# A change to a kernel

A Trainium2 kernel in Tile for eight cores. Each change is traced through the code before it is run; then its result is given, and at the end why.

## The inputs

From the reference program:

~~~python
kernel_name = 'mk_pixart_resid_d1_seqx_r4_f05788'
~~~

The reference program's inputs, by name, type and shape, before any split over the cores:

~~~text
x: bfloat16 [2, 1024, 256]
cond_1024: bfloat16 [2, 256]
ctx_1024: bfloat16 [2, 154, 256]
L0_xcond_q_mu: bfloat16 [1, 1, 256]
L0_xcond_q_logsig: bfloat16 [1, 1, 256]
L0_xcond_lnkv_g: bfloat16 [256]
L0_xcond_lnkv_b: bfloat16 [256]
L0_xcond_lnq_g: bfloat16 [256]
L0_xcond_lnq_b: bfloat16 [256]
L0_xcond_lnm_g: bfloat16 [256]
L0_xcond_lnm_b: bfloat16 [256]
L0_xcond_lnp_g: bfloat16 [256]
L0_xcond_lnp_b: bfloat16 [256]
L0_xcond_wk: bfloat16 [256, 256]
L0_xcond_bk: bfloat16 [256]
L0_xcond_wv: bfloat16 [256, 256]
L0_xcond_bv: bfloat16 [256]
L0_xcond_wq: bfloat16 [256, 256]
L0_xcond_bq: bfloat16 [256]
L0_xcond_wu: bfloat16 [256, 256]
L0_xcond_bu: bfloat16 [256]
L0_xcond_w1: bfloat16 [256, 256]
L0_xcond_b1: bfloat16 [256]
L0_xcond_w2: bfloat16 [256, 256]
L0_xcond_b2: bfloat16 [256]
L0_ffn_gate_w: bfloat16 [32, 256]
L0_ffn_gate_bias: bfloat16 [32]
L0_ffn_w_gate: bfloat16 [32, 128, 256]
L0_ffn_w_up: bfloat16 [32, 128, 256]
L0_ffn_w_down: bfloat16 [32, 256, 128]
L0_ffn_sh_gate: bfloat16 [256, 256]
L0_ffn_sh_up: bfloat16 [256, 256]
L0_ffn_sh_down: bfloat16 [256, 256]
~~~

## The kernel

This version passes the check below.

~~~python
import numpy as np
import concourse.bass as bass
from concourse import mybir
from concourse.masks import make_identity
BF = mybir.dt.bfloat16
F32 = mybir.dt.float32
FR = mybir.dt.float32r
AF = mybir.ActivationFunctionType
OP = mybir.AluOpType
AX = mybir.AxisListType
ALL = [list(range(8))]
NP = 77
LNEXP, GELU = "natural_log_exp_and_others", "gelu_and_others"
def input_shard_spec():
    e = ("core_a", "core_b", "hbm")
    return {
        "x": ("core_a", ("core_b", "hbm"), None),
        "cond_1024": ("core_a", None),
        "ctx_1024": ("core_a", None, None),
        "L0_ffn_w_gate": (e, None, None),
        "L0_ffn_w_up": (e, None, None),
        "L0_ffn_w_down": (e, None, None),
    }
def kernel(tc, ins, outs):
    nc = tc.nc
    V, A, G, T, S = nc.vector, nc.scalar, nc.gpsimd, nc.tensor, nc.sync
    out = outs[0]
    X = lambda n: ins["L0_xcond_" + n].ap()
    W = lambda n: ins["L0_ffn_" + n].ap()
    with tc.sbuf_pool(name="per", bufs=1) as P, tc.sbuf_pool(name="wk", bufs=2) as K, \
            tc.psum_pool(name="ps", bufs=2) as Q:
        every = [P.tile([128, 8, 768], BF, name=f"every{e}") for e in range(4)]
        stx = [P.tile([128, 8, 4], F32, name=f"stx{t}") for t in range(3)]
        yall = [P.tile([128, 8, 256], BF, name=f"yall{j}") for j in range(2)]
        with tc.collective(replica_groups=ALL, sems=9,
                           shared_outs=[t[:] for t in every + stx + yall]) as cc:
            ET = mybir.EngineType
            with tc.manual_schedule(engines={ET.Activation}):
                with tc.manual_schedule(engines={ET.PE, ET.DVE, ET.Pool}):
                    r = body(tc, nc, V, A, G, T, S, ins, out, X, W, P, K, Q, every, stx, yall, cc)
                ffn(tc, nc, V, A, G, T, S, out, P, K, every, yall, cc, *r)
def body(tc, nc, V, A, G, T, S, ins, out, X, W, P, K, Q, every, stx, yall, cc):
    pid = V.partition_id()
    off = nc.s_assert_le((pid >> 2) << 2, 4)
    def bank(tag, shape, dt=F32):
        return Q.tile(shape, dt, tag=tag, name=tag)
    raw = {}
    def vec(eng, t, i, n):
        eng.dma_start(out=t[i:i + 1, :], in_=X(n).unsqueeze(0))
    def mat(eng, name, src):
        t = P.tile([128, 2, 256], BF, name="raw_" + name)
        eng.dma_start(out=t[:], in_=src.rearrange("(c p) j -> p c j", p=128))
        raw[name] = t
    def bcast(eng, name, src):
        t = P.tile([128, src.shape[-1]], BF, name="bc_" + name)
        eng.dma_start(out=t[:], in_=src.partition_broadcast(128))
        return t
    ctx = P.tile([NP, 2, 256], BF, name="ctx")
    S.dma_start(out=ctx[:], in_=ins["ctx_1024"].ap()[0].rearrange("(p j) d -> p j d", j=2))
    x = P.tile([128, 2, 256], BF, name="x")
    A.dma_start(out=x[:], in_=ins["x"].ap()[0].rearrange("(p j) d -> p j d", j=2))
    VN = [["lnkv_g", "lnkv_b"], ["bk", "bv"], ["lnm_g", "lnm_b", "b1"]]
    vecs = [P.tile([len(v), 256], BF, name=f"vecs{i}") for i, v in enumerate(VN)]
    for i, n in enumerate(VN[0]):
        vec(S, vecs[0], i, n)
    ls_b = bcast(S, "ls", X("q_logsig")[0, 0])
    mat(S, "wk", X("wk"))
    mat(S, "wq", X("wq"))
    mu_b = bcast(S, "mu", X("q_mu")[0, 0])
    for i, n in enumerate(VN[1]):
        vec(S, vecs[1], i, n)
    lq_b = bcast(S, "lq", X("lnq_g"))
    mat(S, "wv", X("wv"))
    mat(S, "wu", X("wu"))
    idf = P.tile([128, 128], F32, name="idf")
    make_identity(nc, idf[:])
    for i, n in enumerate(VN[2]):
        vec(G, vecs[2], i, n)
    rows = P.tile([3, 256], BF, name="rows")
    G.dma_start(out=rows[0:1], in_=X("bu").unsqueeze(0))
    G.dma_start(out=rows[1:2], in_=X("b2").unsqueeze(0))
    G.dma_start(out=rows[2:3], in_=ins["cond_1024"].ap())
    mat(S, "w1", X("w1"))
    mat(S, "w2", X("w2"))
    wnat = P.tile([128, 4, 768], BF, name="wnat")
    S.dma_start(out=wnat[:, :, 0:256], in_=W("w_gate").rearrange("e i h -> i e h"))
    S.dma_start(out=wnat[:, :, 256:512], in_=W("w_up").rearrange("e i h -> i e h"))
    for c in range(2):
        S.dma_start(
            out=wnat[:, :, 512 + c * 128:640 + c * 128],
            in_=W("w_down")[:, c * 128:(c + 1) * 128, :].rearrange("e h i -> h e i"))
    gp_b = bcast(S, "gp", X("lnp_g"))
    bp_b = bcast(S, "bp", X("lnp_b"))
    gwn = P.tile([32, 256], BF, name="gwn")
    S.dma_start(out=gwn[:], in_=W("gate_w"))
    gb_b = bcast(S, "gb", W("gate_bias"))
    mat(S, "shg", W("sh_gate"))
    mat(S, "shu", W("sh_up"))
    mat(S, "shd", W("sh_down"))
    A.preload_act_table_set(LNEXP)
    one77 = P.tile([128, 128], F32, name="one77")
    V.memset(one77[:], 1.0)
    eps77 = P.tile([NP, 128], FR, name="eps77")
    V.tensor_scalar(out=eps77[:], in0=one77[:NP], scalar1=1e-8, scalar2=None, op0=OP.mult)
    mean_r = P.tile([128, 128], FR, name="mean_r")
    V.tensor_scalar(out=mean_r[:], in0=one77[:], scalar1=1.0 / 256, scalar2=None, op0=OP.mult)
    mhalf = P.tile([128, 2], F32, name="mhalf")
    V.memset(mhalf[:], -0.5)
    epst = P.tile([128, 1], F32, name="epst")
    V.memset(epst[:], 1e-5)
    stl = [P.tile([128, 4], F32, name=f"st{t}") for t in range(3)]
    for t in stl:
        V.memset(t[:], 0.0)
    VU = P.tile([NP, 2, 258], FR, name="VU")
    for m in range(2):
        V.tensor_copy(out=VU[:, m, 256:258], in_=one77[:NP, 0:2])
    idb = P.tile([128, 128], BF, name="idb")
    V.tensor_copy(out=idb[:], in_=idf[:])
    sel = P.tile([3, 2], FR, name="sel")
    V.tensor_copy(out=sel[:, 0:1], in_=idf[:3, 0:1])
    V.tensor_tensor(out=sel[:, 1:2], in0=idf[:3, 1:2], in1=idf[:3, 2:3], op=OP.add)
    tie = P.tile([128, 32], F32, name="tie")
    G.iota(tie[:], pattern=[[1, 32]], base=0, channel_multiplier=0, allow_small_or_imprecise_dtypes=True)
    G.tensor_scalar(out=tie[:], in0=tie[:], scalar1=-1e-30, scalar2=None, op0=OP.mult)
    def rsq(src, np_, name, scale=1.0):
        n = src.shape[1]
        l = K.tile([128, n], F32, name=name + "l")
        r = K.tile([128, n], F32, name=name + "r")
        A.activation(out=l[:np_], in_=src, func=AF.Ln, bias=epst[:np_], scale=scale)
        A.activation(out=r[:np_], in_=l[:np_], func=AF.Exp, scale=-0.5)
        return r
    def bn(s, np_, name):
        st = K.tile([128, 6], F32, name=name + "st")
        V.bn_stats(out=st[:np_], in_=s)
        return st
    def agg(st, np_, name):
        mv = K.tile([128, 2], F32, name=name + "mv")
        V.bn_aggr(out=mv[:np_], in_=st[:np_])
        return mv
    def mstat(s, name):
        return agg(bn(s, 128, name), 128, name)
    J = range(2)
    cst = [bn(ctx[:, j], NP, f"lc{j}") for j in J]
    cmv = [agg(cst[j], NP, f"lc{j}") for j in J]
    cr_ = [rsq(cmv[j][:NP, 1:2], NP, f"lc{j}") for j in J]
    E_b = P.tile([128, 256], F32, name="E_b")
    A.activation(out=E_b[:], in_=ls_b[:], func=AF.Exp)
    xst = [bn(x[:, j], 128, f"lx{j}") for j in J]
    zc = [P.tile([NP, 256], F32, name=f"zc{j}") for j in J]
    for j in J:
        V.tensor_scalar(out=zc[j][:], in0=ctx[:, j], scalar1=cmv[j][:NP, 0:1], scalar2=cr_[j][:NP],
                        op0=OP.subtract, op1=OP.mult)
    xmv = [agg(xst[j], 128, f"lx{j}") for j in J]
    xr = [rsq(xmv[j][:, 1:2], 128, f"lx{j}") for j in J]
    wr = {}
    def conv(name):
        t = P.tile([128, 2, 256], FR, name="r_" + name)
        G.tensor_copy(out=t[:], in_=raw[name][:])
        wr[name] = t
    vcol = [P.tile([128, 2, len(v)], F32, name=f"vcol{i}") for i, v in enumerate(VN)]
    def columns(i, tag="O"):
        n = len(VN[i])
        vps = bank(tag, [128, 2, 4], BF)
        for c in range(2):
            T.transpose(vps[:, c, 0:n], vecs[i][:, c * 128:(c + 1) * 128], idb[:n, :n])
        V.tensor_copy(out=vcol[i][:], in_=vps[:, :, 0:n])
    def col(n, c):
        i = [i for i in range(3) if n in VN[i]][0]
        k = VN[i].index(n)
        return vcol[i][:, c, k:k + 1]
    columns(0)
    N2 = 2 * NP
    xps = [bank("B", [128, 2, NP]) for c in range(2)]
    for c in range(2):
        for j in J:
            T.transpose(xps[c][:, j], zc[j][:, c * 128:(c + 1) * 128], idf[:NP, :NP])
    a0 = []
    def scaled(j):
        a = K.tile([128, 256], F32, name=f"a{j}")
        V.scalar_tensor_tensor(out=a[:], in0=x[:, j], scalar=xmv[j][:, 0:1], in1=E_b[:], op0=OP.subtract, op1=OP.mult)
        a0.append(a)
    s = [None, None]
    def slot(j):
        s[j] = K.tile([128, 256], F32, name=f"s{j}")
        V.scalar_tensor_tensor(out=s[j][:], in0=a0[j][:], scalar=xr[j][:], in1=mu_b[:], op0=OP.mult, op1=OP.add)
    scaled(0)
    xinT = P.tile([128, 2, N2], FR, name="xinT")
    V.tensor_scalar(out=xinT[:, 0], in0=xps[0][:].rearrange("p j n -> p (j n)"),
                    scalar1=col("lnkv_g", 0), scalar2=col("lnkv_b", 0), op0=OP.mult, op1=OP.add)
    A.activation(out=xinT[:, 1], in_=xps[1][:].rearrange("p j n -> p (j n)"), func=AF.Identity,
                 scale=col("lnkv_g", 1), bias=col("lnkv_b", 1))
    conv("wk")
    conv("wv")
    scaled(1)
    wqp = bank("C", [128, 2, 256], BF)
    for c in range(2):
        for d in range(2):
            T.transpose(wqp[:, c, d * 128:(d + 1) * 128], raw["wq"][:, d, c * 128:(c + 1) * 128], idb[:])
    columns(1, "A")
    kps = bank("O", [128, 2, N2])
    for o in range(2):
        for c in range(2):
            T.matmul(kps[:, o], lhsT=wr["wk"][:, c, o * 128:(o + 1) * 128], rhs=xinT[:, c],
                     start=(c == 0), stop=(c == 1))
    vT = P.tile([128, 2, N2], FR, name="vT")
    vps = bank("O", [128, 2, N2])
    for o in range(2):
        for c in range(2):
            T.matmul(vps[:, o], lhsT=wr["wv"][:, c, o * 128:(o + 1) * 128], rhs=xinT[:, c],
                     start=(c == 0), stop=(c == 1))
    wqg = P.tile([128, 2, 256], F32, name="wqg")
    wqs = P.tile([128, 2], F32, name="wqs")
    wqT = P.tile([128, 2, 256], FR, name="wqT")
    for c in range(2):
        V.tensor_tensor_reduce(out=wqg[:, c], in0=wqp[:, c], in1=lq_b[:], scale=16.0, scalar=0.0,
                               op0=OP.mult, op1=OP.add, accum_out=wqs[:, c:c + 1])
    V.tensor_scalar(out=wqs[:], in0=wqs[:], scalar1=-1.0 / 256, scalar2=None, op0=OP.mult)
    slot(0)
    kT = P.tile([128, 2, N2], FR, name="kT")
    A.activation(out=kT[:, 0], in_=kps[:, 0], func=AF.Identity, bias=col("bk", 0), scale=1.0)
    V.tensor_scalar(out=kT[:, 1], in0=kps[:, 1], scalar1=col("bk", 1), scalar2=None, op0=OP.add)
    slot(1)
    for c in range(2):
        A.activation(out=wqT[:, c], in_=wqg[:, c], func=AF.Identity, bias=wqs[:, c:c + 1], scale=1.0)
    for o in range(2):
        A.activation(out=vT[:, o], in_=vps[:, o], func=AF.Identity, bias=col("bv", o), scale=1.0)
    class Stage:
        pass
    def stage_a(logits):
        g = Stage()
        g.Rb = K.tile([128, 256], F32, name="Rb")
        g.sT = [K.tile([128, 2, 128], FR, name=f"sT{j}") for j in J]
        g.mvs = [mstat(s[j][:], f"lq{j}") for j in J]
        sp = [flip(bank, T, s[j], idf) for j in J]
        rr = []
        for j in J:
            A.copy(out=g.sT[j][:], in_=sp[j][:])
            if j == 1:
                logits(g, None)
            rr.append(rsq(g.mvs[j][:, 1:2], 128, f"lq{j}"))
        rp = []
        logits(g, [(0, 0), (0, 1)])
        rp.append(spread(bank, T, rr[0], idf))
        logits(g, [(1, 0)])
        rp.append(spread(bank, T, rr[1], idf))
        logits(g, [(1, 1)])
        for j in J:
            A.copy(out=g.Rb[:, j * 128:(j + 1) * 128], in_=rp[j][:])
        return g
    Am = P.tile([128, 2, N2], FR, name="Am")
    def amat(g, l):
        if l is not None:
            return
        aps = [bank("C", [128, N2]) for o in range(2)]
        for o in range(2):
            for c in range(2):
                T.matmul(aps[o][:], lhsT=wqT[:, c, o * 128:(o + 1) * 128], rhs=kT[:, c], start=(c == 0), stop=(c == 1))
        V.tensor_copy(out=Am[:, 0], in_=aps[0][:])
        A.copy(out=Am[:, 1], in_=aps[1][:])
        columns(2)
    ga = stage_a(amat)
    def center(dst, src, np_, name, eng):
        mv = agg(bn(src, np_, name), np_, name)
        eng.tensor_scalar(out=dst, in0=src, scalar1=mv[:np_, 0:1], scalar2=None, op0=OP.subtract)
    w1g = P.tile([128, 2, 256], FR, name="w1g")
    b1p = P.tile([128, 2], F32, name="b1p")
    wuc = P.tile([128, 2, 256], FR, name="wuc")
    w2c = P.tile([128, 2, 256], FR, name="w2c")
    crow = P.tile([3, 256], FR, name="crow")
    for c in range(2):
        center(wuc[:, c], raw["wu"][:, c], 128, f"wu{c}", G)
    w1u = P.tile([128, 2, 256], FR, name="w1u")
    lmb = P.tile([128, 2], BF, name="lmb")
    V.tensor_copy(out=lmb[:], in_=vcol[2][:, :, 1])
    for c in range(2):
        A.activation(out=w1u[:, c], in_=raw["w1"][:, c], func=AF.Copy, scale=col("lnm_g", c))
    def prep_mid():
        mp = bank("A", [128, 256])
        for c in range(2):
            T.matmul(mp[:], lhsT=mean_r[:], rhs=w1u[:, c], start=(c == 0), stop=(c == 1))
        bps = bank("A", [128, 2])
        for o in range(2):
            for c in range(2):
                T.matmul(bps[:, o:o + 1], lhsT=raw["w1"][:, c, o * 128:(o + 1) * 128], rhs=lmb[:, c:c + 1],
                         start=(c == 0), stop=(c == 1))
        pss = []
        for m in range(2):
            pss.append(bank("O", [NP, 256]))
            for c in range(2):
                T.matmul(pss[m][:], lhsT=vT[:, c, m * NP:(m + 1) * NP], rhs=wuc[:, c], start=(c == 0), stop=False)
        center(crow[:], rows[:], 3, "cr", V)
        for m in range(2):
            T.matmul(pss[m][:], lhsT=sel[:, 0:1].to_broadcast([3, NP]), rhs=crow[:], start=False, stop=True)
        for m in range(2):
            A.copy(out=VU[:, m, 0:256], in_=pss[m][:])
        for c in range(2):
            V.tensor_tensor(out=w1g[:, c], in0=w1u[:, c], in1=mp[:], op=OP.subtract)
        V.tensor_tensor(out=b1p[:], in0=bps[:], in1=vcol[2][:, :, 2], op=OP.add)
    def prep_late():
        for c in range(2):
            center(w2c[:, c], raw["w2"][:, c], 128, f"w2{c}", G)
    sh = P.tile([128, 3, 2, 256], BF, name="sh")
    gwT = P.tile([128, 2, 32], BF, name="gwT")
    Bx = [P.tile([128, 256], F32, name=f"Bx{j}") for j in range(2)]
    def expert_in(e):
        tp = bank("O", [128, 768], BF)
        for b in range(6):
            T.transpose(tp[:, b * 128:(b + 1) * 128], wnat[:, e, b * 128:(b + 1) * 128], idb[:])
        return tp
    def expert_out(e, tp):
        mine = P.tile([128, 768], BF, name=f"mine{e}")
        A.copy(out=mine[:], in_=tp[:])
        cc.remote_dma_broadcast_einops(every[e][:], mine[:], remote_sem=cc.sems[e], repeat="R p f -> S p R f")
        cc.wait_inc(cc.sems[e], 16, acquire=[every[e][:]])
    def shared_in(i):
        tp = bank("O", [128, 2, 256], BF)
        for c in range(2):
            for o in range(2):
                T.transpose(tp[:, c, o * 128:(o + 1) * 128], raw[["shg", "shu", "shd"][i]][:, o, c * 128:(c + 1) * 128],
                            idb[:])
        return tp
    def shared_out(i, tp):
        A.copy(out=sh[:, i], in_=tp[:])
    def gate_in():
        gps = bank("O", [128, 2, 32], BF)
        for c in range(2):
            T.transpose(gps[:, c], gwn[:, c * 128:(c + 1) * 128], idb[:32, :32])
        return gps
    def warm(n):
        ps = bank("A", [128, 512])
        for _ in range(n):
            T.matmul(ps[:], lhsT=idb[:], rhs=raw["wk"][:].rearrange("p c j -> p (c j)"), start=True, stop=True)
    def attention():
        for t in range(3):
            nms = []
            lg = [bank("B", [NP, 256]) for m in range(2)]
            def logits(g, l):
                for j, m in l or []:
                    for c in range(2):
                        T.matmul(lg[m][:, j * 128:(j + 1) * 128], lhsT=Am[:, c, m * NP:(m + 1) * NP],
                                 rhs=g.sT[j][:, c], start=(c == 0), stop=(c == 1))
            if t == 0:
                g, _ = ga, logits(ga, [(0, 0), (1, 0), (0, 1), (1, 1)])
            else:
                g = stage_a(logits)
            Rb, mvs = g.Rb, g.mvs
            if t == 1:
                for j in J:
                    G.tensor_tensor(out=Bx[j][:], in0=x[:, j], in1=bp_b[:], op=OP.add)
            st = stl[t]
            e = K.tile([NP, 2, 256], FR, name="e")
            ls = K.tile([NP, 2, 256], F32, name="ls")
            nm = K.tile([NP, 2], F32, name="nm")
            for m in range(2):
                V.tensor_tensor_reduce(out=ls[:, m], in0=lg[m][:], in1=Rb[:NP], scale=1.0, scalar=-3.0e38,
                                       op0=OP.mult, op1=OP.max, accum_out=nm[:, m:m + 1])
                V.tensor_scalar(out=st[:NP, m:m + 1], in0=nm[:, m:m + 1], scalar1=-1.0, scalar2=None, op0=OP.mult)
                A.activation(out=e[:, m], in_=ls[:, m], func=AF.Exp, bias=st[:NP, m:m + 1], scale=1.0,
                             accum_out=st[:NP, 2 + m:3 + m])
            if t == 0:
                prep_mid()
            cc.remote_dma_broadcast_einops(stx[t][:], st[:], remote_sem=cc.sems[4 + t], repeat="R p f -> S p R f")
            cc.wait_inc(cc.sems[4 + t], 16, acquire=[stx[t][:]])
            up = [bank("C", [128, 258]) for j in J]
            for j in J:
                for m in range(2):
                    T.matmul(up[j][:], lhsT=eps77[:], rhs=VU[:, m], start=(m == 0), stop=False)
            ti = [expert_in(2 * t), expert_in(2 * t + 1)] if t < 2 else [shared_in(0), shared_in(1)]
            if t:
                warm(6)
            for j in J:
                n_ = K.tile([128, 1], F32, name=f"nms{j}")
                V.tensor_scalar(out=n_[:], in0=mvs[j][:, 0:1], scalar1=-1.0, scalar2=None, op0=OP.mult)
                nms.append((n_, mvs[j]))
            if t == 2:
                shared_out(0, ti[0])
            elif t:
                expert_out(2 * t, ti[0])
            grp = stx[t][:NP, bass.ds(off, 4), :]
            d = K.tile([NP, 2, 4], F32, name="d")
            for c in range(2):
                V.tensor_scalar(out=d[:, c], in0=grp[:, :, c], scalar1=st[:NP, c:c + 1], scalar2=-80.0,
                                op0=OP.subtract, op1=OP.max)
            w = K.tile([NP, 2, 4], F32, name="w")
            A.activation(out=w[:], in_=d[:], func=AF.Exp, scale=-1.0)
            if t == 2:
                shared_out(1, ti[1])
                t2 = shared_in(2)
                shared_out(2, t2)
                t3 = gate_in()
                A.copy(out=gwT[:], in_=t3[:])
            else:
                if t == 0:
                    expert_out(0, ti[0])
                expert_out(2 * t + 1, ti[1])
            ws = K.tile([NP, 2, 4], F32, name="ws")
            Ss = K.tile([NP, 2], F32, name="Ss")
            for c in range(2):
                V.scalar_tensor_tensor(out=ws[:, c], in0=w[:, c], scalar=1.0, in1=grp[:, :, 2 + c],
                                       op0=OP.mult, op1=OP.mult, accum_out=Ss[:, c:c + 1])
            V.reciprocal(out=Ss[:], in_=Ss[:])
            fVU = K.tile([NP, 2, 258], FR, name="fVU")
            for m in range(2):
                V.tensor_scalar(out=fVU[:, m], in0=VU[:, m], scalar1=Ss[:, m:m + 1], scalar2=None, op0=OP.mult)
            if t == 0:
                prep_late()
            for j in J:
                for m in range(2):
                    T.matmul(up[j][:], lhsT=e[:, m, j * 128:(j + 1) * 128], rhs=fVU[:, m], start=False, stop=(m == 1))
            sn, np_, gT = [], [], []
            for j in J:
                rd = K.tile([128, 1], F32, name=f"rd{j}")
                V.reciprocal(out=rd[:], in_=up[j][:, 256:257])
                q = K.tile([128, 256], F32, name=f"sn{j}")
                V.scalar_tensor_tensor(out=q[:], in0=up[j][:, 0:256], scalar=rd[:], in1=s[j][:], op0=OP.mult,
                                       op1=OP.add)
                sn.append(q)
                np_.append(flip(bank, T, q, idf))
            warm(2)
            m2 = K.tile([128, 2], F32, name="m2")
            for j in J:
                jk = K.tile([128, 256], F32, name=f"jk{j}")
                A.activation(out=jk[:], in_=sn[j][:], func=AF.Square, bias=nms[j][0][:], scale=1.0,
                             accum_out=m2[:, j:j + 1])
            A.preload_act_table_set(GELU)
            v2 = K.tile([128, 2], F32, name="v2")
            G.tensor_scalar(out=v2[:], in0=m2[:], scalar1=1.0 / 256, scalar2=1e-5, op0=OP.mult, op1=OP.add)
            rm = K.tile([128, 2], F32, name="rm")
            G.tensor_tensor(out=rm[:], in0=v2[:], in1=mhalf[:], op=OP.pow)
            op = []
            nT = K.tile([128, 2, 256], FR, name="nT")
            for j in J:
                V.tensor_copy(out=nT[:, :, j * 128:(j + 1) * 128], in_=np_[j][:])
            hp = [bank("B", [128, 256]) for o in range(2)]
            rp = bank("O", [128, 2, 128])
            Rm = K.tile([128, 256], F32, name="Rm")
            for o in range(2):
                for c in range(2):
                    T.matmul(hp[o][:], lhsT=w1g[:, c, o * 128:(o + 1) * 128], rhs=nT[:, c],
                             start=(c == 0), stop=(c == 1))
                if o == 0:
                    for j in J:
                        T.transpose(rp[:, j], rm[:, j:j + 1].to_broadcast([128, 128]), idf[:])
            warm(2)
            A.copy(out=Rm[:], in_=rp[:].rearrange("p j k -> p (j k)"))
            for o in range(2):
                hh = K.tile([128, 256], F32, name="hh")
                V.tensor_tensor(out=hh[:], in0=hp[o][:], in1=Rm[:], op=OP.mult)
                gT.append(K.tile([128, 256], FR, name=f"gT{o}"))
                A.activation(out=gT[o][:], in_=hh[:], func=AF.Gelu, bias=b1p[:, o:o + 1], scale=1.0)
            for j in J:
                op.append(bank("C", [128, 256]))
                T.matmul(op[j][:], lhsT=sel[:, 1:2].to_broadcast([3, 128]), rhs=crow[:], start=True, stop=False)
            A.preload_act_table_set(LNEXP)
            s3, mv3, r3, a = [], [], [], []
            for c in range(2):
                for j in J:
                    T.matmul(op[j][:], lhsT=gT[c][:, j * 128:(j + 1) * 128], rhs=w2c[:, c], start=False, stop=(c == 1))
            warm(7)
            for j in J:
                s3.append(K.tile([128, 256], F32, name=f"s3{j}"))
                V.scalar_tensor_tensor(out=s3[j][:], in0=sn[j][:], scalar=nms[j][1][:, 0:1], in1=op[j][:],
                                       op0=OP.subtract, op1=OP.add)
                a.append(K.tile([128, 256], F32, name=f"a{j}"))
                G.tensor_tensor(out=a[j][:], in0=s3[j][:], in1=gp_b[:], op=OP.mult)
            mv3.append(mstat(s3[0][:], "lp0"))
            m3 = K.tile([128, 1], F32, name="m3")
            jk = K.tile([128, 256], F32, name="jk1")
            A.activation(out=jk[:], in_=s3[1][:], func=AF.Square, accum_out=m3[:])
            r3.append(rsq(mv3[0][:, 1:2], 128, "lp0"))
            r3.append(rsq(m3[:], 128, "lp1", scale=1.0 / 256))
            for j in J:
                s[j] = K.tile([128, 256], F32, name=f"s{j}")
                V.scalar_tensor_tensor(out=s[j][:], in0=a[j][:], scalar=r3[j][:], in1=(bp_b if t < 2 else Bx[j])[:],
                                       op0=OP.mult, op1=OP.add)
    attention()
    return s, idf, idb, gb_b, tie, sh, gwT, rsq, agg, bn, bank
def ffn(tc, nc, V, A, G, T, S, out, P, K, every, yall, cc, s, idf, idb, gb_b, tie, sh, gwT, rsq, agg, bn, bank):
    J = range(2)
    x2 = s
    hTs, combs, hs = [], [], []
    for j in J:
        mv = agg(bn(x2[j][:], 128, f"lh{j}"), 128, f"lh{j}")
        r = rsq(mv[:, 1:2], 128, f"lh{j}")
        h = K.tile([128, 256], F32, name=f"z{j}")
        V.tensor_scalar(out=h[:], in0=x2[j][:], scalar1=mv[:, 0:1], scalar2=r[:], op0=OP.subtract, op1=OP.mult)
        hs.append(h)
    for j, h in enumerate(hs):
        tp = bank("A", [128, 2, 128])
        for c in range(2):
            T.transpose(tp[:, c], h[:, c * 128:(c + 1) * 128], idf[:])
        hi = P.tile([128, 2, 128], BF, name=f"hi{j}")
        lo = P.tile([128, 2, 128], BF, name=f"lo{j}")
        A.copy(out=hi[:], in_=tp[:])
        V.tensor_tensor(out=lo[:], in0=tp[:], in1=hi[:], op=OP.subtract)
        hTs.append((hi, lo))
    A.preload_act_table(AF.Silu)
    for j in J:
        rl = bank("B", [128, 32])
        for i, a in enumerate(hTs[j]):
            for c in range(2):
                T.matmul(rl[:], lhsT=a[:, c], rhs=gwT[:, c], start=(i + c == 0), stop=(i + c == 2))
        combs.append(route(K, P, V, A, rl, gb_b, tie, j))
    for j in J:
        hT, cb = hTs[j][0], combs[j]
        o = bank("O", [128, 256])
        gps = bank("A", [128, 2, 128])
        ups = bank("B", [128, 2, 128])
        for w_, ps in ((0, gps), (1, ups)):
            for q in range(2):
                for c in range(2):
                    T.matmul(ps[:, q], lhsT=sh[:, w_, c, q * 128:(q + 1) * 128], rhs=hT[:, c],
                             start=(c == 0), stop=(c == 1))
        sg = K.tile([128, 2, 128], BF, name="ssg")
        A.activation(out=sg[:], in_=gps[:], func=AF.Silu)
        ac = K.tile([128, 2, 128], BF, name="sac")
        V.tensor_tensor(out=ac[:], in0=ups[:], in1=sg[:], op=OP.mult)
        for q in range(2):
            T.matmul(o[:], lhsT=ac[:, q], rhs=sh[:, 2, q], start=(q == 0), stop=False)
        for b in range(8):
            ex = [(el, r) for el in range(4) for r in range(8)][b * 4:b * 4 + 4]
            cps = bank("C", [128, 4, 128])
            gps = bank("A", [128, 4, 128])
            ups = bank("B", [128, 4, 128])
            for k, (el, r) in enumerate(ex):
                ee = r * 4 + el
                T.matmul(cps[:, k], lhsT=cb[:, ee:ee + 1].to_broadcast([128, 128]), rhs=idb[:],
                         start=True, stop=True)
            for ps, base in ((ups, 256), (gps, 0)):
                for k, (el, r) in enumerate(ex):
                    for c in range(2):
                        T.matmul(ps[:, k], lhsT=every[el][:, r, base + c * 128:base + (c + 1) * 128],
                                 rhs=hT[:, c], start=(c == 0), stop=(c == 1))
            sg = K.tile([128, 4, 128], BF, name="sg")
            cs = K.tile([128, 4, 128], BF, name="cs")
            uc = K.tile([128, 4, 128], BF, name="uc")
            ac = K.tile([128, 4, 128], BF, name="ac")
            A.copy(out=cs[:], in_=cps[:])
            V.tensor_tensor(out=uc[:], in0=ups[:], in1=cs[:], op=OP.mult)
            A.activation(out=sg[:], in_=gps[:], func=AF.Silu)
            V.tensor_tensor(out=ac[:], in0=uc[:], in1=sg[:], op=OP.mult)
            for k, (el, r) in enumerate(ex):
                T.matmul(o[:], lhsT=ac[:, k], rhs=every[el][:, r, 512:768], start=False, stop=(b == 7 and k == 3))
        y = P.tile([128, 256], BF, name=f"y{j}")
        V.tensor_tensor(out=y[:], in0=o[:], in1=x2[j][:], op=OP.add)
        cc.remote_dma_broadcast_einops(yall[j][:], y[:], remote_sem=cc.sems[7 + j], repeat="R p f -> S p R f")
        cc.wait_inc(cc.sems[7 + j], 16, acquire=[yall[j][:]])
        S.dma_start(
            out=out[:, :, :].flatten_outer_dims().rearrange("(r p j) d -> p r j d", p=128, j=2)[:, :, j, :],
            in_=yall[j][:])
def flip(bank, T, z, idf):
    tp = bank("A", [128, 2, 128])
    for c in range(2):
        T.transpose(tp[:, c], z[:, c * 128:(c + 1) * 128], idf[:])
    return tp
def spread(bank, T, r, idf):
    rp = bank("O", [128, 128])
    T.transpose(rp[:], r[:, 0:1].to_broadcast([128, 128]), idf[:])
    return rp
def route(K, P, V, A, rl, gb_b, tie, j):
    th = K.tile([128, 32], F32, name="th")
    A.activation(out=th[:], in_=rl[:], func=AF.Tanh, scale=0.5)
    sc = K.tile([128, 32], F32, name="sc")
    V.tensor_scalar(out=sc[:], in0=th[:], scalar1=0.5, scalar2=0.5, op0=OP.mult, op1=OP.add)
    sb = K.tile([128, 8, 2, 2], F32, name="sb")
    V.tensor_tensor(out=sb[:].rearrange("p a b c -> p (a b c)"), in0=sc[:], in1=gb_b[:], op=OP.add)
    m = K.tile([128, 8, 2], F32, name="gm")
    sm = K.tile([128, 8, 2], F32, name="gsm")
    V.tensor_tensor(out=m[:], in0=sb[:, :, :, 0], in1=sb[:, :, :, 1], op=OP.max)
    V.tensor_tensor(out=sm[:], in0=sb[:, :, :, 0], in1=sb[:, :, :, 1], op=OP.add)
    g1 = K.tile([128, 8], F32, name="g1")
    g2 = K.tile([128, 8], F32, name="g2")
    V.tensor_tensor(out=g1[:], in0=m[:, :, 0], in1=m[:, :, 1], op=OP.add)
    V.tensor_tensor(out=g2[:], in0=sm[:, :, 0], in1=sm[:, :, 1], op=OP.max)
    V.tensor_tensor(out=g1[:], in0=g1[:], in1=g2[:], op=OP.max)
    t8 = K.tile([128, 8], F32, name="t8")
    V.max(out=t8[:], in_=g1[:])
    mk = K.tile([128, 8, 4], F32, name="mk")
    V.scalar_tensor_tensor(out=mk[:], in0=g1[:].unsqueeze(2).to_broadcast([128, 8, 4]), scalar=t8[:, 3:4],
                           in1=sb[:].rearrange("p a b c -> p a (b c)"), op0=OP.is_ge, op1=OP.mult)
    mf = mk[:].rearrange("p a b -> p (a b)")
    V.tensor_tensor(out=mf, in0=mf, in1=tie[:], op=OP.add)
    e8 = K.tile([128, 8], F32, name="e8")
    V.max(out=e8[:], in_=mf)
    w = K.tile([128, 32], F32, name="rw")
    sw = K.tile([128, 1], F32, name="sw")
    V.scalar_tensor_tensor(out=w[:], in0=mf, scalar=e8[:, 7:8], in1=sc[:], op0=OP.is_ge, op1=OP.mult,
                           accum_out=sw[:])
    V.tensor_scalar(out=sw[:], in0=sw[:], scalar1=1e-20, scalar2=None, op0=OP.add)
    V.reciprocal(out=sw[:], in_=sw[:])
    cb = P.tile([128, 32], BF, name=f"cb{j}")
    V.tensor_scalar(out=cb[:], in0=w[:], scalar1=sw[:], scalar2=2.5, op0=OP.mult, op1=OP.mult)
    return cb
~~~

## The check

Each version is built for the chip and then run in the instruction-level simulator with its race detector on. The run must end, and the outputs must be finite and agree with the reference within bounds. A version can fail by a data race, a semaphore race, a deadlock, NaN or inf, wrong values, a read of memory that it has not written, or a refusal by the build. The simulator fills memory that was never written with NaN and refuses most reads of bytes that still belong to an earlier tile. Tile gives a tile its slot at its first write; tiles of one tag take their slots in the order in which the code first writes them, while other ready work may be reordered; a deadlock over slots is found when the kernel is built.

## Change 1, to the kernel above

~~~diff
--- before.py
+++ after.py
@@ -28,17 +28,19 @@
     X = lambda n: ins["L0_xcond_" + n].ap()
     W = lambda n: ins["L0_ffn_" + n].ap()
     with tc.sbuf_pool(name="per", bufs=1) as P, tc.sbuf_pool(name="wk", bufs=2) as K, \
+            tc.sbuf_pool(name="wk4", bufs=4) as K4, \
+            tc.tile_pool(name="dr", bufs=1, space=bass.MemoryType.DRAM) as D, \
             tc.psum_pool(name="ps", bufs=2) as Q:
         every = [P.tile([128, 8, 768], BF, name=f"every{e}") for e in range(4)]
         stx = [P.tile([128, 8, 4], F32, name=f"stx{t}") for t in range(3)]
-        yall = [P.tile([128, 8, 256], BF, name=f"yall{j}") for j in range(2)]
-        with tc.collective(replica_groups=ALL, sems=9,
+        yall = [P.tile([128, 8, n], BF, name=f"yall{j}") for j, n in enumerate((256, 128, 128))]
+        with tc.collective(replica_groups=ALL, sems=10,
                            shared_outs=[t[:] for t in every + stx + yall]) as cc:
             ET = mybir.EngineType
             with tc.manual_schedule(engines={ET.Activation}):
                 with tc.manual_schedule(engines={ET.PE, ET.DVE, ET.Pool}):
                     r = body(tc, nc, V, A, G, T, S, ins, out, X, W, P, K, Q, every, stx, yall, cc)
-                ffn(tc, nc, V, A, G, T, S, out, P, K, every, yall, cc, *r)
+                    ffn(tc, nc, V, A, G, T, S, out, P, K, K4, D, every, yall, cc, *r)
 def body(tc, nc, V, A, G, T, S, ins, out, X, W, P, K, Q, every, stx, yall, cc):
     pid = V.partition_id()
     off = nc.s_assert_le((pid >> 2) << 2, 4)
@@ -228,8 +230,8 @@
         pass
     def stage_a(logits):
         g = Stage()
-        g.Rb = K.tile([128, 256], F32, name="Rb")
-        g.sT = [K.tile([128, 2, 128], FR, name=f"sT{j}") for j in J]
+        g.Rb = K.tile([128, 256], F32, name="Rb", bufs=1)
+        g.sT = [K.tile([128, 2, 128], FR, name=f"sT{j}", bufs=1) for j in J]
         g.mvs = [mstat(s[j][:], f"lq{j}") for j in J]
         sp = [flip(bank, T, s[j], idf) for j in J]
         rr = []
@@ -348,8 +350,8 @@
                 for j in J:
                     G.tensor_tensor(out=Bx[j][:], in0=x[:, j], in1=bp_b[:], op=OP.add)
             st = stl[t]
-            e = K.tile([NP, 2, 256], FR, name="e")
-            ls = K.tile([NP, 2, 256], F32, name="ls")
+            e = K.tile([NP, 2, 256], FR, name="e", bufs=1)
+            ls = K.tile([NP, 2, 256], F32, name="ls", bufs=1)
             nm = K.tile([NP, 2], F32, name="nm")
             for m in range(2):
                 V.tensor_tensor_reduce(out=ls[:, m], in0=lg[m][:], in1=Rb[:NP], scale=1.0, scalar=-3.0e38,
@@ -399,7 +401,7 @@
                 V.scalar_tensor_tensor(out=ws[:, c], in0=w[:, c], scalar=1.0, in1=grp[:, :, 2 + c],
                                        op0=OP.mult, op1=OP.mult, accum_out=Ss[:, c:c + 1])
             V.reciprocal(out=Ss[:], in_=Ss[:])
-            fVU = K.tile([NP, 2, 258], FR, name="fVU")
+            fVU = K.tile([NP, 2, 258], FR, name="fVU", bufs=1)
             for m in range(2):
                 V.tensor_scalar(out=fVU[:, m], in0=VU[:, m], scalar1=Ss[:, m:m + 1], scalar2=None, op0=OP.mult)
             if t == 0:
@@ -419,7 +421,7 @@
             warm(2)
             m2 = K.tile([128, 2], F32, name="m2")
             for j in J:
-                jk = K.tile([128, 256], F32, name=f"jk{j}")
+                jk = K.tile([128, 256], F32, name=f"jk{j}", bufs=1)
                 A.activation(out=jk[:], in_=sn[j][:], func=AF.Square, bias=nms[j][0][:], scale=1.0,
                              accum_out=m2[:, j:j + 1])
             A.preload_act_table_set(GELU)
@@ -428,12 +430,12 @@
             rm = K.tile([128, 2], F32, name="rm")
             G.tensor_tensor(out=rm[:], in0=v2[:], in1=mhalf[:], op=OP.pow)
             op = []
-            nT = K.tile([128, 2, 256], FR, name="nT")
+            nT = K.tile([128, 2, 256], FR, name="nT", bufs=1)
             for j in J:
                 V.tensor_copy(out=nT[:, :, j * 128:(j + 1) * 128], in_=np_[j][:])
             hp = [bank("B", [128, 256]) for o in range(2)]
             rp = bank("O", [128, 2, 128])
-            Rm = K.tile([128, 256], F32, name="Rm")
+            Rm = K.tile([128, 256], F32, name="Rm", bufs=1)
             for o in range(2):
                 for c in range(2):
                     T.matmul(hp[o][:], lhsT=w1g[:, c, o * 128:(o + 1) * 128], rhs=nT[:, c],
@@ -456,7 +458,7 @@
             for c in range(2):
                 for j in J:
                     T.matmul(op[j][:], lhsT=gT[c][:, j * 128:(j + 1) * 128], rhs=w2c[:, c], start=False, stop=(c == 1))
-            warm(7)
+            warm(7 if t < 2 else 17)
             for j in J:
                 s3.append(K.tile([128, 256], F32, name=f"s3{j}"))
                 V.scalar_tensor_tensor(out=s3[j][:], in0=sn[j][:], scalar=nms[j][1][:, 0:1], in1=op[j][:],
@@ -475,79 +477,110 @@
                                        op0=OP.mult, op1=OP.add)
     attention()
     return s, idf, idb, gb_b, tie, sh, gwT, rsq, agg, bn, bank
-def ffn(tc, nc, V, A, G, T, S, out, P, K, every, yall, cc, s, idf, idb, gb_b, tie, sh, gwT, rsq, agg, bn, bank):
+def ffn(tc, nc, V, A, G, T, S, out, P, K, K4, D, every, yall, cc, s, idf, idb, gb_b, tie, sh, gwT, rsq, agg, bn, bank):
     J = range(2)
     x2 = s
-    hTs, combs, hs = [], [], []
-    for j in J:
-        mv = agg(bn(x2[j][:], 128, f"lh{j}"), 128, f"lh{j}")
-        r = rsq(mv[:, 1:2], 128, f"lh{j}")
-        h = K.tile([128, 256], F32, name=f"z{j}")
-        V.tensor_scalar(out=h[:], in0=x2[j][:], scalar1=mv[:, 0:1], scalar2=r[:], op0=OP.subtract, op1=OP.mult)
-        hs.append(h)
-    for j, h in enumerate(hs):
-        tp = bank("A", [128, 2, 128])
+    st = [bn(x2[j][:], 128, f"lh{j}") for j in J]
+    mv = K.tile([128, 2, 2], F32, name="lhmv")
+    for j in J:
+        V.bn_aggr(out=mv[:, j], in_=st[j][:])
+    r = rsq(mv[:, :, 1], 128, "lh")
+    A.preload_act_table(AF.Silu)
+    hT = P.tile([128, 2, 256], BF, name="hT")
+    lo = P.tile([128, 2, 256], BF, name="lo")
+    tps = []
+    for j in J:
+        h = K.tile([128, 256], F32, name=f"z{j}", bufs=1)
+        V.tensor_scalar(out=h[:], in0=x2[j][:], scalar1=mv[:, j, 0:1], scalar2=r[:, j:j + 1], op0=OP.subtract,
+                        op1=OP.mult)
+        tp = bank("C", [128, 2, 128])
         for c in range(2):
             T.transpose(tp[:, c], h[:, c * 128:(c + 1) * 128], idf[:])
-        hi = P.tile([128, 2, 128], BF, name=f"hi{j}")
-        lo = P.tile([128, 2, 128], BF, name=f"lo{j}")
-        A.copy(out=hi[:], in_=tp[:])
-        V.tensor_tensor(out=lo[:], in0=tp[:], in1=hi[:], op=OP.subtract)
-        hTs.append((hi, lo))
-    A.preload_act_table(AF.Silu)
-    for j in J:
-        rl = bank("B", [128, 32])
-        for i, a in enumerate(hTs[j]):
-            for c in range(2):
-                T.matmul(rl[:], lhsT=a[:, c], rhs=gwT[:, c], start=(i + c == 0), stop=(i + c == 2))
-        combs.append(route(K, P, V, A, rl, gb_b, tie, j))
-    for j in J:
-        hT, cb = hTs[j][0], combs[j]
-        o = bank("O", [128, 256])
-        gps = bank("A", [128, 2, 128])
-        ups = bank("B", [128, 2, 128])
-        for w_, ps in ((0, gps), (1, ups)):
+        tps.append(tp)
+    sl = [slice(j * 128, (j + 1) * 128) for j in J]
+    V.tensor_copy(out=hT[:, :, sl[0]], in_=tps[0][:])
+    A.copy(out=hT[:, :, sl[1]], in_=tps[1][:])
+    for j in J:
+        V.tensor_tensor(out=lo[:, :, sl[j]], in0=tps[j][:], in1=hT[:, :, sl[j]], op=OP.subtract)
+    act = []
+    nb = [0]
+    def gate_up(wg, wu, dst):
+        gps = bank("A", [128, 2, 256])
+        ups = bank("BC"[nb[0] % 2], [128, 2, 256])
+        nb[0] += 1
+        for ps, w in ((gps, wg), (ups, wu)):
             for q in range(2):
                 for c in range(2):
-                    T.matmul(ps[:, q], lhsT=sh[:, w_, c, q * 128:(q + 1) * 128], rhs=hT[:, c],
-                             start=(c == 0), stop=(c == 1))
-        sg = K.tile([128, 2, 128], BF, name="ssg")
+                    T.matmul(ps[:, q], lhsT=w(q, c), rhs=hT[:, c], start=(c == 0), stop=(c == 1))
+        sg = K4.tile([128, 2, 256], BF, name="sg")
         A.activation(out=sg[:], in_=gps[:], func=AF.Silu)
-        ac = K.tile([128, 2, 128], BF, name="sac")
-        V.tensor_tensor(out=ac[:], in0=ups[:], in1=sg[:], op=OP.mult)
+        return lambda: V.tensor_tensor(out=dst, in0=ups[:], in1=sg[:], op=OP.mult)
+    sac = P.tile([128, 2, 256], BF, name="sac")
+    mults = [gate_up(lambda q, c: sh[:, 0, c, q * 128:(q + 1) * 128],
+                     lambda q, c: sh[:, 1, c, q * 128:(q + 1) * 128], sac[:])]
+    rl = bank("O", [128, 2, 32])
+    for j in J:
+        for i, a in enumerate((hT, lo)):
+            for c in range(2):
+                T.matmul(rl[:, j], lhsT=a[:, c, sl[j]], rhs=gwT[:, c], start=(i + c == 0), stop=(i + c == 2))
+    th = K.tile([128, 64], F32, name="th")
+    A.activation(out=th[:], in_=rl[:].rearrange("p j e -> p (j e)"), func=AF.Tanh, scale=0.5)
+    mults.pop()()
+    steps, cb = route(K, P, V, th, gb_b, tie)
+    acts = [P.tile([128, 4, 256], BF, name=f"act{k}") for k in range(8)]
+    cB = [P.tile([128, 32, 128], BF, name=f"cB{j}") for j in J]
+    scratch = D.tile([64, 128], BF, name="cscr")
+    cT = P.tile([64, 128], BF, name="cT")
+    def combine(j, k):
+        V.tensor_tensor(out=acts[k][:, :, sl[j]], in0=acts[k][:, :, sl[j]], in1=cB[j][:, 4 * k:4 * k + 4], op=OP.mult)
+    for b in range(16):
+        k = b // 2
+        e0 = 2 * b
+        def wsl(base):
+            return lambda q, c: every[(e0 + q) % 4][:, (e0 + q) // 4, base + c * 128:base + (c + 1) * 128]
+        mults.append(gate_up(wsl(0), wsl(256), acts[k][:, (b % 2) * 2:(b % 2) * 2 + 2]))
+        for _ in range(5):
+            if steps:
+                steps.pop(0)()
+        mults.pop(0)()
+        if b == 4:
+            assert not steps
+            cps = bank("O", [64, 128], BF)
+            T.transpose(cps[:], cb[:].rearrange("p j e -> p (j e)"), idb[:])
+            V.tensor_copy(out=cT[:], in_=cps[:])
+            S.dma_start(out=scratch[:], in_=cT[:])
+            for j in J:
+                S.dma_start(out=cB[j][:].rearrange("p e t -> p (e t)"),
+                            in_=scratch[j * 32:(j + 1) * 32, :].rearrange("e t -> (e t)").partition_broadcast(128))
+        if b >= 12:
+            for k_ in ((0, 1), (2, 3), (4, 5), (6,))[b - 12]:
+                combine(0, k_)
+    combine(0, 7)
+    outr = out[:, :, :].flatten_outer_dims().rearrange("(r p j) d -> p r j d", p=128, j=2)
+    def finish(j, o, lo_, hi_):
+        y = P.tile([128, hi_ - lo_], BF, name=f"y{j}{lo_}")
+        V.tensor_tensor(out=y[:], in0=o[:, 0:hi_ - lo_], in1=x2[j][:, lo_:hi_], op=OP.add)
+        yy = yall[j + (lo_ > 0)]
+        sem = cc.sems[7 + j + (lo_ > 0)]
+        cc.remote_dma_broadcast_einops(yy[:], y[:], remote_sem=sem, repeat="R p f -> S p R f")
+        cc.wait_inc(sem, 16, acquire=[yy[:]])
+        S.dma_start(out=outr[:, :, j, lo_:hi_], in_=yy[:])
+    def down(j, lo_, hi_):
+        o = bank("O", [128, 256])
+        n = hi_ - lo_
         for q in range(2):
-            T.matmul(o[:], lhsT=ac[:, q], rhs=sh[:, 2, q], start=(q == 0), stop=False)
-        for b in range(8):
-            ex = [(el, r) for el in range(4) for r in range(8)][b * 4:b * 4 + 4]
-            cps = bank("C", [128, 4, 128])
-            gps = bank("A", [128, 4, 128])
-            ups = bank("B", [128, 4, 128])
-            for k, (el, r) in enumerate(ex):
-                ee = r * 4 + el
-                T.matmul(cps[:, k], lhsT=cb[:, ee:ee + 1].to_broadcast([128, 128]), rhs=idb[:],
-                         start=True, stop=True)
-            for ps, base in ((ups, 256), (gps, 0)):
-                for k, (el, r) in enumerate(ex):
-                    for c in range(2):
-                        T.matmul(ps[:, k], lhsT=every[el][:, r, base + c * 128:base + (c + 1) * 128],
-                                 rhs=hT[:, c], start=(c == 0), stop=(c == 1))
-            sg = K.tile([128, 4, 128], BF, name="sg")
-            cs = K.tile([128, 4, 128], BF, name="cs")
-            uc = K.tile([128, 4, 128], BF, name="uc")
-            ac = K.tile([128, 4, 128], BF, name="ac")
-            A.copy(out=cs[:], in_=cps[:])
-            V.tensor_tensor(out=uc[:], in0=ups[:], in1=cs[:], op=OP.mult)
-            A.activation(out=sg[:], in_=gps[:], func=AF.Silu)
-            V.tensor_tensor(out=ac[:], in0=uc[:], in1=sg[:], op=OP.mult)
-            for k, (el, r) in enumerate(ex):
-                T.matmul(o[:], lhsT=ac[:, k], rhs=every[el][:, r, 512:768], start=False, stop=(b == 7 and k == 3))
-        y = P.tile([128, 256], BF, name=f"y{j}")
-        V.tensor_tensor(out=y[:], in0=o[:], in1=x2[j][:], op=OP.add)
-        cc.remote_dma_broadcast_einops(yall[j][:], y[:], remote_sem=cc.sems[7 + j], repeat="R p f -> S p R f")
-        cc.wait_inc(cc.sems[7 + j], 16, acquire=[yall[j][:]])
-        S.dma_start(
-            out=out[:, :, :].flatten_outer_dims().rearrange("(r p j) d -> p r j d", p=128, j=2)[:, :, j, :],
-            in_=yall[j][:])
+            T.matmul(o[:, 0:n], lhsT=sac[:, q, sl[j]], rhs=sh[:, 2, q, lo_:hi_], start=(q == 0), stop=False)
+        for k in range(8):
+            if j == 0:
+                combine(1, k)
+            for i in range(4):
+                e = 4 * k + i
+                T.matmul(o[:, 0:n], lhsT=acts[k][:, i, sl[j]], rhs=every[e % 4][:, e // 4, 512 + lo_:512 + hi_],
+                         start=False, stop=(e == 31))
+        finish(j, o, lo_, hi_)
+    down(0, 0, 256)
+    down(1, 0, 128)
+    down(1, 128, 256)
 def flip(bank, T, z, idf):
     tp = bank("A", [128, 2, 128])
     for c in range(2):
@@ -557,37 +590,43 @@
     rp = bank("O", [128, 128])
     T.transpose(rp[:], r[:, 0:1].to_broadcast([128, 128]), idf[:])
     return rp
-def route(K, P, V, A, rl, gb_b, tie, j):
-    th = K.tile([128, 32], F32, name="th")
-    A.activation(out=th[:], in_=rl[:], func=AF.Tanh, scale=0.5)
-    sc = K.tile([128, 32], F32, name="sc")
-    V.tensor_scalar(out=sc[:], in0=th[:], scalar1=0.5, scalar2=0.5, op0=OP.mult, op1=OP.add)
-    sb = K.tile([128, 8, 2, 2], F32, name="sb")
-    V.tensor_tensor(out=sb[:].rearrange("p a b c -> p (a b c)"), in0=sc[:], in1=gb_b[:], op=OP.add)
-    m = K.tile([128, 8, 2], F32, name="gm")
-    sm = K.tile([128, 8, 2], F32, name="gsm")
-    V.tensor_tensor(out=m[:], in0=sb[:, :, :, 0], in1=sb[:, :, :, 1], op=OP.max)
-    V.tensor_tensor(out=sm[:], in0=sb[:, :, :, 0], in1=sb[:, :, :, 1], op=OP.add)
-    g1 = K.tile([128, 8], F32, name="g1")
-    g2 = K.tile([128, 8], F32, name="g2")
-    V.tensor_tensor(out=g1[:], in0=m[:, :, 0], in1=m[:, :, 1], op=OP.add)
-    V.tensor_tensor(out=g2[:], in0=sm[:, :, 0], in1=sm[:, :, 1], op=OP.max)
-    V.tensor_tensor(out=g1[:], in0=g1[:], in1=g2[:], op=OP.max)
-    t8 = K.tile([128, 8], F32, name="t8")
-    V.max(out=t8[:], in_=g1[:])
-    mk = K.tile([128, 8, 4], F32, name="mk")
-    V.scalar_tensor_tensor(out=mk[:], in0=g1[:].unsqueeze(2).to_broadcast([128, 8, 4]), scalar=t8[:, 3:4],
-                           in1=sb[:].rearrange("p a b c -> p a (b c)"), op0=OP.is_ge, op1=OP.mult)
-    mf = mk[:].rearrange("p a b -> p (a b)")
-    V.tensor_tensor(out=mf, in0=mf, in1=tie[:], op=OP.add)
-    e8 = K.tile([128, 8], F32, name="e8")
-    V.max(out=e8[:], in_=mf)
-    w = K.tile([128, 32], F32, name="rw")
-    sw = K.tile([128, 1], F32, name="sw")
-    V.scalar_tensor_tensor(out=w[:], in0=mf, scalar=e8[:, 7:8], in1=sc[:], op0=OP.is_ge, op1=OP.mult,
-                           accum_out=sw[:])
-    V.tensor_scalar(out=sw[:], in0=sw[:], scalar1=1e-20, scalar2=None, op0=OP.add)
-    V.reciprocal(out=sw[:], in_=sw[:])
-    cb = P.tile([128, 32], BF, name=f"cb{j}")
-    V.tensor_scalar(out=cb[:], in0=w[:], scalar1=sw[:], scalar2=2.5, op0=OP.mult, op1=OP.mult)
-    return cb
+def route(K, P, V, th, gb_b, tie):
+    J = range(2)
+    def t(n, *sh, dt=F32):
+        return K.tile([128, *sh], dt, name=n)
+    sc, sb, m, sm = t("sc", 64), t("sb", 16, 2, 2), t("gm", 16, 2), t("gsm", 16, 2)
+    g1, g2, t8, mk, e8 = t("g1", 16), t("g2", 16), t("t8", 2, 8), t("mk", 2, 8, 4), t("e8", 2, 8)
+    w, sw = t("rw", 2, 32), t("sw", 2)
+    cb = P.tile([128, 2, 32], BF, name="cb")
+    mf = mk[:].rearrange("p j a b -> p j (a b)")
+    b2 = [128, 2, 32]
+    steps = [
+        lambda: V.tensor_scalar(out=sc[:], in0=th[:], scalar1=0.5, scalar2=0.5, op0=OP.mult, op1=OP.add),
+        lambda: V.tensor_tensor(out=sb[:].rearrange("p (j a) b c -> p j (a b c)", j=2),
+                                in0=sc[:].rearrange("p (j e) -> p j e", j=2),
+                                in1=gb_b[:].unsqueeze(1).to_broadcast(b2), op=OP.add),
+        lambda: V.tensor_tensor(out=m[:], in0=sb[:, :, :, 0], in1=sb[:, :, :, 1], op=OP.max),
+        lambda: V.tensor_tensor(out=sm[:], in0=sb[:, :, :, 0], in1=sb[:, :, :, 1], op=OP.add),
+        lambda: V.tensor_tensor(out=g1[:], in0=m[:, :, 0], in1=m[:, :, 1], op=OP.add),
+        lambda: V.tensor_tensor(out=g2[:], in0=sm[:, :, 0], in1=sm[:, :, 1], op=OP.max),
+        lambda: V.tensor_tensor(out=g1[:], in0=g1[:], in1=g2[:], op=OP.max),
+    ]
+    for j in J:
+        steps.append(lambda j=j: V.max(out=t8[:, j], in_=g1[:, j * 8:(j + 1) * 8]))
+    for j in J:
+        steps.append(lambda j=j: V.scalar_tensor_tensor(
+            out=mk[:, j], in0=g1[:, j * 8:(j + 1) * 8].unsqueeze(2).to_broadcast([128, 8, 4]), scalar=t8[:, j, 3:4],
+            in1=sb[:].rearrange("p (j a) b c -> p j a (b c)", j=2)[:, j], op0=OP.is_ge, op1=OP.mult))
+    steps.append(lambda: V.tensor_tensor(out=mf, in0=mf, in1=tie[:].unsqueeze(1).to_broadcast(b2), op=OP.add))
+    for j in J:
+        steps.append(lambda j=j: V.max(out=e8[:, j], in_=mf[:, j]))
+    for j in J:
+        steps.append(lambda j=j: V.scalar_tensor_tensor(
+            out=w[:, j], in0=mf[:, j], scalar=e8[:, j, 7:8], in1=sc[:, j * 32:(j + 1) * 32], op0=OP.is_ge,
+            op1=OP.mult, accum_out=sw[:, j:j + 1]))
+    steps.append(lambda: V.tensor_scalar(out=sw[:], in0=sw[:], scalar1=1e-20, scalar2=None, op0=OP.add))
+    steps.append(lambda: V.reciprocal(out=sw[:], in_=sw[:]))
+    for j in J:
+        steps.append(lambda j=j: V.tensor_scalar(out=cb[:, j], in0=w[:, j], scalar1=sw[:, j:j + 1], scalar2=2.5,
+                                                 op0=OP.mult, op1=OP.mult))
+    return steps, cb
~~~

### Trace

**Step 1. The diff, hunk by hunk.**
- Pools: adds `K4` (SBUF, bufs=4) and `D` (DRAM). `yall` becomes three tiles of widths 256, 128, 128, `sems` goes 9→10, and `ffn` moves inside the inner `manual_schedule` (PE, DVE, Pool).
- `stage_a`: `Rb` and `sT{j}` get bufs=1.
- Attention: `e`, `ls`, `fVU`, `jk{j}`, `nT`, `Rm` get bufs=1, and `warm(7)` becomes 17 at t=2.
- `ffn`: both token halves are joined. New are `hT`, `lo`, `sac`, `acts`, `cB`, `scratch`, `cT`, `gate_up` (PSUM A, B/C), `combine`, `down`, `finish`.
- `route`: becomes a list of closures over doubled shapes, returning `cb` [128,2,32].

**Step 2. Semaphores and shared outputs.** `sem = cc.sems[7 + j + (lo_ > 0)]`. The calls `down(0,0,256)`, `down(1,0,128)`, `down(1,128,256)` give 7, 8, 9. The experts hold 0..3 and the statistics 4..6, so all ten are distinct and each is incremented by one broadcast. `yall[0]`, `[1]`, `[2]` have widths 256, 128, 128, matching each `y`. The names `y00`, `y10`, `y1128` differ. No semaphore is shared.

**Step 3. Single-buffer tiles.** Can bufs=1 wedge the ordered engines? At t=1 `A.copy(out=g.sT[j]...)` needs the readers of the old `sT`, which are the logits matmuls of t=0, earlier in PE order. `Rb` is last read by `V.tensor_tensor_reduce` of the former t. `e` and `fVU` are last read by the `up` matmuls, `nT` by the `hp` matmuls, `Rm` by the `hh` multiplies. Each reader is written before the next writer and waits on nothing written later.

The name `jk1` appears twice: `f"jk{j}"` with bufs=1, and `name="jk1"` with the default 2. Neither is read, so one slot or two gives the same result. Whether the builder objects to two counts is not shown by any line; this stays a small risk.

**Step 4. SBUF space.** In bytes per partition.
- P up to the FFN: `every` 49152, `yall` 8192, nine raw matrices 9216, `wnat` 6144, `mine` 6144, and the remainder about 43.3 KB, giving roughly 122176.
- New in P: `hT`+`lo` 2048, `sac` 1024, `cb` 128, `acts` 8·2048 = 16384, `cB` 2·8192 = 16384, `cT` 256, `y` 1024. P reaches 159424.
- K: the a, s, sn, s3, gT pairs are 4096 each (20480), `hh` 2048, the single-buffer set Rb 1024, sT 2048, e 2048, ls 2048, fVU 2080, nT 2048, Rm 1024, z 2048, jk at most 3072, routing tiles about 3650, statistics and small tiles about 3.9 KB. That is about 47456.
- K4: 4·1024 = 4096.

The total is about 210976 against about 208 KiB usable, as the Trainium skill's SBUF page puts it. It fits by about 2 KB, which is narrow.

**Step 5. Norm and transposes.** `rsq(mv[:, :, 1], 128, "lh")` has shape [128,2], so `l` and `r` are [128,2] and `r[:, j:j + 1]` is legal. Both columns are written by `V.bn_aggr(out=mv[:, j]...)`. `tps` takes the two C slots, released by the `s3` reads of `op`. `hT[:, :, sl[1]]` comes from ACT, and the `lo` of j=1 reads it on DVE: a tracked RAW, so the two readers of that bank are ordered too.

**Step 6. PSUM groups.** Tags A, B, C, O at two slots make eight banks. `gps` is 2·256·4 = 2048 bytes, exactly one bank. In `gate_up`, q=0 closes at c=1 before q=1 starts. The Trainium skill's PSUM page says `first_mm` clears bits over the whole bank, not data, so the finished q=0 is kept. `rl[:, j]` has i+c of 0,1,1,2: one start, one stop, j=0 closed before j=1. In `down`, the start is only at q=0 of `sac` and the stop at e=31, on one accumulator in its own bank.

**Step 7. Slot order in the b loop.** The shared `ups` takes B; b=0 takes C, b=1 B, b=15 B. A at b needs the silu of b−2, and B or C the multiply two uses before. In the loop, `mults.append` is followed by `pop(0)` in the same trip, so every multiply is on DVE before the slot returns. The shared multiply pops after `th`; `th` needs `rl`, which needs `lo`, earlier on DVE. No cycle.

**Step 8. Routing steps.** The list length is 7+2+2+1+2+2+2+2 = 20. Five per trip empties it at b=3, so `assert not steps` at b=4 holds and `cb` is complete. Are the closures bound late? The loops use `j=j`; the others name fixed tiles. `sb` as "p (j a) b c -> p j (a b c)" is [128,2,32], matching the broadcast bias. `V.max` reads 8 values of `g1` per half, and `sc[:, j * 32:...]` pairs with `mf[:, j]`. The arithmetic equals the old one per half.

**Step 9. Coefficient path.** The transpose gives `cps` [64,128], bf16 as its input, row j·32+e. `cT` goes to `scratch`, then rows j·32..j·32+31 go flat to 128 partitions: 4096 elements into `cB[j]` [128,32·128]. Could the read overtake the write? DMA order on a queue does not order a read after a write, but `scratch` is a pool tile and its RAW is tracked. `cB` is first read at b=12. S does not wait on DVE work after b=4.

**Step 10. Combine indices.** Expert e is at `every[e % 4][:, e // 4]`, the old `ee = r * 4 + el`. b=0 fills `acts[0][:, 0:2]`, b=9 `acts[4][:, 2:4]`, b=15 `acts[7][:, 2:4]`. `combine(0, ·)` covers 0..6 in the loop: at b=12 acts 0,1 are done since b=3, and at b=15 act 6 since b=13. 7 follows. `combine(1,k)` runs in `down(0)` for all k, before both `down(1)` calls, and never twice. It touches columns 128..255 while PE reads 0..127.

**Step 11. Down and output.** `acts[k][:, i, sl[j]]` is [128,128] and the rhs [128,n]. The third O tile reuses the first, released by the `y` add of `finish(0)`, already on DVE. `outr[:, :, j, lo_:hi_]` is [128,8,n] like `yy`, and the three writes are disjoint and cover the output. Every core broadcasts and waits in one order. The weighting now follows the bf16 activation product, one rounding in a different place; the residual stays fp32 until `y`.

**Step 12. Weighing.** No certain fault was found. The residual risks are the SBUF margin of about 2 KB and the two counts under `jk1`. The riskiest new access is the broadcast read of `scratch`, closed by `S.dma_start(out=scratch[:], in_=cT[:])` on a tracked pool tile. The forecast is that it passes.

Verdict before the run: it passes the check (chance of passing: 84 in 100).

### Result

The version was refused by the build.

~~~text
AssertionError: In a pool, same tags must have the same bufs, align_bytes and offset, but bufs 2 != 1 or align_bytes 32 != 32 or offset None != None for jk1
~~~

## Trying a fix

Step 3 named this risk. In pool K, `f"jk{j}"` at j=1 asks tag jk1 for bufs=1; the unchanged `name="jk1"` tile asks for the default 2, hence 2 != 1. Both must ask alike; 1 on the second keeps the saved space.

~~~diff
--- before.py
+++ after.py
@@ -468,5 +468,5 @@
             mv3.append(mstat(s3[0][:], "lp0"))
             m3 = K.tile([128, 1], F32, name="m3")
-            jk = K.tile([128, 256], F32, name="jk1")
+            jk = K.tile([128, 256], F32, name="jk1", bufs=1)
             A.activation(out=jk[:], in_=s3[1][:], func=AF.Square, accum_out=m3[:])
             r3.append(rsq(mv3[0][:, 1:2], 128, "lp0"))
~~~

Every tile of tag jk1 now has one slot. Both are written only by ScalarE activations in code order and never read, so the slot returns without a wait on later work. By the trace's count, which allowed 3072 bytes for jk, 1024 bytes come back. No other tag in K has two counts. What remains is whatever the early build refusal hid, above all the narrow SBUF margin and the new DRAM round trip. Chance of passing: 85 in 100.

The patched version passed the check.

The pass confirms that the two counts were the only obstacle to the build, and that layout and values hold in the simulator; the patched version was not run on a chip. The patch cures the fault for the check. It gives up a second slot for scratch that nothing reads and one engine writes in code order. A distinct name for the second tile would also remove the disagreement, but it takes more space where the trace left about 2 KB, and no run here shows that such a layout fits.

## Why change 1 failed

Tiles of one tag in one pool share one set of slots, so they must ask for the same `bufs`, and a tile given a name and no `tag=` takes its tag from that name. The rule comes from the build's assertion. Before the change neither Square scratch carried a `bufs`, so both took the count with which pool `K` is opened, and that agreement protected them.

On a chip. The build refuses this version, so no program exists and nothing reaches a chip.

The trace in hindsight. Step 3 went wrong. It saw the very pair, "The name `jk1` appears twice", then argued that the tiles are never read and left the disagreement as "a small risk". That answers whether data survive, not whether one tag may carry two counts. The exact assertion is shown only by the message, but one set of slots cannot have two counts, and the doubt deserved first rank, not 84 for a pass. Step 12 repeated the low weight.

The view of `sb` that matches the broadcast bias is "p (j a) b c -> p j (a b c)", which is [128,2,32]. The pattern "p (j a) b c -> p j a (b c)" gives [128,2,8,4] and serves the writes of `mk`.

Step 4's total near 208 KiB rests on lump sums ("about 43.3 KB", "about 3.9 KB") although the margin was about 2 KB, so it should have been added in bytes. The patched version, in which `jk1` takes one slot, shows that its layout fits.

To carry over. When a change sets `bufs` on one tile of a pool, search that pool for every other tile whose `tag=` or, without one, whose name, f-strings expanded, or, without a name, whose variable gives the same tag, and check that all ask for the same count. The assertion asks the same of `align_bytes` and `offset`.
